# A change to a kernel

A Trainium2 kernel in raw Bass. Each change is traced through the code before it is run; then its result is given, and at the end why.

## The inputs

From the reference program:

~~~python
kernel_name = 'mk_conv_preact_d4_conv_nchw8_r4_8d78a8'
~~~

The reference program's inputs, by name, type and shape:

~~~text
x: float32 [4, 8, 256, 256]
L0_conv_weight: float32 [8, 8, 3, 3]
L0_conv_bias: float32 [8]
L1_conv_weight: float32 [8, 8, 3, 3]
L1_conv_bias: float32 [8]
L2_conv_w1: float32 [8, 256, 1024]
L2_conv_b1: float32 [8, 1024]
L2_conv_w2: float32 [8, 1024, 256]
L2_conv_b2: float32 [8, 256]
L3_conv_weight: float32 [8, 8, 3, 3]
L3_conv_bias: float32 [8]
~~~

## The kernel

This version passes the check below.

~~~python
from contextlib import ExitStack
import concourse.bass as bass
from concourse import mybir
ALU = mybir.AluOpType
ACT = mybir.ActivationFunctionType
F32 = mybir.dt.float32
F16 = mybir.dt.float16
U32 = mybir.dt.uint32
ds = bass.ds
P = 128
NB, NC, NH, NW = 4, 8, 256, 256
R = 8
W2 = 2
HALF_P = NC * R
NT = NH // R
NJ = NW // W2
IMG = NT * NJ
CH = 512
NCH = IMG // CH
TC = CH // NJ
NPR = NCH // 2
QUAD = 4
NQ = NCH // QUAD
PITCH = NJ + 2
GROUP = 2 * R * W2
EPS = 1e-5
NE, NF = 8, 1024
LAST = NE - 2
ENDING = ((LAST, 0, LAST), (LAST + 1, 0, LAST + 1), (LAST, 1, LAST + 2), (LAST + 1, 1, LAST + 3))
FT = NF // P
DH = W2
NPAIR = NB // 2
TT = 2 * NT
XS, WS, HS = 64.0, 256.0, 16.0
HK = 48
KH = HK + 1
ABOVE, BELOW, THIRD, DEAL = 0, 1, 2, 3
SIDE, EDGE, CWN = P, P + HALF_P, P + 2 * HALF_P
RING = 5
G_RING = 4
G2_BANK, TR_BANK, STAT_BANK = 4, 6, 5
L3_BANKS = (1, 2, 3, 0, 4)
WARM_UP = 8
WARM_TILES = 14
THIRDS_BY_ACT = ((0, 0), (11, 0), (11, 1),)
RSTD_STEPS = 3
HALO_HALF = 128
X0_CUTS = (0, 3, 5, 7, 8)
PRODUCTS = ((0, 0), (1, 0), (0, 1))
def pieces(g):
    if g == 0:
        return [(0, 1), (1, 1), (2, 2), (4, 1), (5, 1), (6, 2)]
    return [(0, 2), (2, 2), (4, 1), (5, 1), (6, 2)]
PIECES = [(g, i, n) for g in range(12) for i, n in pieces(g)]
PIECE_OF = {(g, i + k): m for m, (g, i, n) in enumerate(PIECES) for k in range(n)}
FIRST_PIECE = {g: PIECE_OF[g, 0] for g in range(12)}
ORDER = [("c", g, i) for g in range(8) for i in range(NCH)]
ORDER += [("y", b, i) for b in range(3) for i in range(NCH)]
ORDER += [("c", 8, i) for i in range(QUAD)] + [("y", 3, 0), ("y", 3, 1)]
ORDER += [("c", 8, i) for i in range(QUAD, NCH)] + [("y", 3, i) for i in range(2, NCH)]
ORDER += [("c", g, i) for g in range(9, 12) for i in range(NCH)]
X_NEW_AT = {k: n + 1 for n, k in enumerate(ORDER)}
PREPARED = {(6, 0, 1): (0, 1), (6, QUAD, 0): (2, 3), (6, QUAD, 1): (4, 5),
            (7, 0, 0): (6, 7), (7, 0, 1): (8, 9), (7, QUAD, 0): (10, 11),
            (7, QUAD, 1): (12, 13, 14, 15)}
def stat_of_step(g):
    return g if g < 8 else g + 4
def image_of_step(g):
    return g % 4
SLOTS = 3
SLOT = [g % SLOTS for g in range(8)] + [g % SLOTS for g in range(4)]
HAD = [max((f for f in range(g) if SLOT[f] == SLOT[g]), default=None) for g in range(12)]
USES = [SLOT[:g].count(SLOT[g]) for g in range(12)]
def bass_program(nc, x, consts, ones, cw, w1, w2, out):
    ctx = ExitStack()
    def at(name, offset, shape, dt):
        return nc.alloc_sbuf_tensor_at(name, shape, dt, offset=offset)
    def sem(name):
        return nc.alloc_semaphore(name)
    base = (nc.sbuf_base + 31) // 32 * 32
    X_OFF = base
    XY_OFF = X_OFF + NB * IMG * 4
    XN_OFF = XY_OFF + NB * IMG * 4
    XN_SLOT = 2 * NT * PITCH * 2
    HALO_OFF = XN_OFF + 2 * XN_SLOT
    CW_OFF = HALO_OFF + 2 * XN_SLOT
    SCR_OFF = CW_OFF + 3 * 2 * CWN * 2
    C_OFF = SCR_OFF + 2 * 2 * CH * 4
    X = at("X", X_OFF, [P, NB * IMG], F32)
    XT = at("XT", XY_OFF, [P, NPAIR, TT, DH, NC, 2, R], F16)
    YT = at("YT", XY_OFF, [P, NPAIR, TT, DH, NC, R], F32)
    XN = [at(f"XN{s}", XN_OFF + s * XN_SLOT, [P, 2, NT, PITCH], F16) for s in range(2)]
    HALO = [at(f"HALO{s}", HALO_OFF + s * XN_SLOT, [P, 2, NT, PITCH], F16) for s in range(2)]
    THIRD_OFF = XY_OFF + 3 * IMG * 4 - 2 * XN_SLOT
    XN.append(at("XN2", THIRD_OFF, [P, 2, NT, PITCH], F16))
    HALO.append(at("HALO2", THIRD_OFF + XN_SLOT, [P, 2, NT, PITCH], F16))
    HID = [at(f"HID{p}", XN_OFF + p * XN_SLOT, [P, 2, FT, CH], F16) for p in range(NPAIR)]
    W1F = at("W1F", HALO_OFF, [P, DH * NF], F32)
    W1S = at("W1S", HALO_OFF + DH * NF * 4, [P, 2, DH * NF], F16)
    W2F = at("W2F", HALO_OFF + XN_SLOT, [P, FT * NW], F32)
    W2S = at("W2S", HALO_OFF + XN_SLOT + FT * NW * 4, [P, 2, FT * NW], F16)
    PRE = at("PRE", XY_OFF + 3 * IMG * 4, [P, NCH, CH], F32)
    PRE3 = at("PRE3", XN_OFF + XN_SLOT, [P, NCH, CH], F32)
    CWF = at("CWF", XY_OFF, [P, 3, CWN], F32)
    CWT = at("CWT", CW_OFF, [P, 2, 3, CWN], F16)
    SCR = at("SCR", SCR_OFF, [P, 2, 2 * CH], F32)
    o = C_OFF
    CONST = at("CONST", o, [P, 2 * P + (FT + DH) * NE], F32); o += (2 * P + (FT + DH) * NE) * 4
    ST = at("ST", o, [P, 4, NCH, 6], F32); o += 4 * NCH * 6 * 4
    MV = at("MV", o, [P, 16, 2], F32); o += 16 * 2 * 4
    SM = at("SM", o, [P, 16, 5], F32); o += 16 * 5 * 4
    SC = at("SC", o, [P, 16, 2], F32); o += 16 * 2 * 4
    RS = at("RS", o, [P, 8], F32); o += 32
    assert o <= nc.sbuf_usable_end, (o, nc.sbuf_usable_end)
    IDF, GRP, BT = CONST[:, 0:P], CONST[:, P:2 * P], CONST[:, 2 * P:]
    HALF = RS[:, 2:3]
    PS = nc.alloc_psum_tensor("PS", [P, 8 * CH], F32)
    def bank(k, p0=0, p1=P):
        if isinstance(k, int):
            return PS[p0:p1, k * CH:(k + 1) * CH]
        return PS[p0:p1, ds(k * CH, CH)]
    def conv_bank(q):
        return q % RING if q < 8 * NCH else L3_BANKS[(q - 8 * NCH) % RING]
    def stat_psum(n, col):
        k = 0 if n == 13 else STAT_BANK
        return PS[:, k * CH + col:k * CH + col + 1]
    def pre(m):
        return PRE[:, m % NCH] if m < 3 * NCH else PRE3[:, m % NCH]
    def xt_part(m, part):
        b, j = m // NCH, m % NCH
        tt = (b % 2) * NT + j * TC
        return XT[:, b // 2, tt:tt + TC, :, :, part, :].rearrange("p t h c r -> p (t h c) r")
    def tr_bank(m):
        return bank(TR_BANK + m % 2).rearrange("p (k r) -> p k r", r=R)
    def yt_part(e, p, dh):
        if isinstance(e, int):
            return YT[:, p, :, dh, e, :]
        return YT[:, p, :, dh, ds(e, 1), :].rearrange("p t e r -> p t (e r)")
    def x_chunk(b, i, n=1):
        return X[:, b * IMG + i * CH:b * IMG + (i + n) * CH]
    x0_in = [sem(f"x0_in{k}") for k in range(4)]
    x1_in = [sem(f"x1_in{k}") for k in range(2)]
    x2_in, x3_in = sem("x2_in"), sem("x3_in")
    cst_in, cw_in = sem("cst_in"), sem("cw_in")
    ones_in = [sem(f"ones_in{s}") for s in range(SLOTS)]
    halo_a = [sem(f"halo_a{s}") for s in range(SLOTS)]
    halo_b = [sem(f"halo_b{s}") for s in range(SLOTS)]
    w1_in, w2_in = sem("w1_in"), sem("w2_in")
    out_done = sem("out_done")
    half_ok = sem("half_ok")
    pads_ok = [sem(f"pads_ok{s}") for s in range(SLOTS)]
    zero_ok = [sem(f"zero_ok{s}") for s in range(SLOTS)]
    cw_hi, cw_whole, cw_ok = sem("cw_hi"), sem("cw_whole"), sem("cw_ok")
    bn_ok = sem("bn_ok")
    mv_ok = sem("mv_ok")
    mean_mm = sem("mean_mm")
    dev_ok = sem("dev_ok")
    spread_ok = sem("spread_ok")
    var_mm = sem("var_mm")
    var_ok = sem("var_ok")
    rstd_ok = sem("rstd_ok")
    norm_ok = sem("norm_ok")
    xn_ok = sem("xn_ok")
    hi_ok = sem("hi_ok")
    lo_ok = sem("lo_ok")
    cross_mm = sem("cross_mm")
    conv_mm = sem("conv_mm")
    x_new = sem("x_new")
    pre_ok = sem("pre_ok")
    pre_mm = sem("pre_mm")
    xt_hi = sem("xt_hi")
    xt_lo = sem("xt_lo")
    w1_hi, w1_ok = sem("w1_hi"), sem("w1_ok")
    w2_hi, w2_ok = sem("w2_hi"), sem("w2_ok")
    g1_mm = sem("g1_mm")
    gelu_ok = sem("gelu_ok")
    hid_hi, hid_ok = sem("hid_hi"), sem("hid_ok")
    g2_mm = sem("g2_mm")
    yt_ok = sem("yt_ok")
    ty_mm = sem("ty_mm")
    def shifted_rows(queue, s, rows, src_rows, by, t0, nt, shift, signal):
        run = (nt - 1) * PITCH + NJ
        src = XN[s][src_rows].rearrange("p k t j -> p k (t j)")
        n = src.shape[0]
        dst = HALO[s][rows:rows + DEAL * (n - 1) + 1:DEAL].rearrange("p k t j -> p k (t j)")
        f = (t0 + by) * PITCH + 1 + shift
        queue.dma_start(dst[:, :, t0 * PITCH:t0 * PITCH + run], src[:, :, f:f + run]
                        ).then_inc(signal, 16)
    def neighbours(t0, t1):
        return ((0, R - 1, -1, max(t0, 1), t1), (1, 0, 1, t0, min(t1, NT - 1)))
    def halo_columns(queue, s, t0, t1, signal):
        for below, row, by, u0, u1 in neighbours(t0, t1):
            for half in range(2):
                shifted_rows(queue, s, half * HALF_P + (BELOW if below else ABOVE),
                             slice(row, P, R), by, u0, u1 - u0, 0, signal)
    def halo_thirds(queue, s, t0, t1, signal):
        for below, row, by, u0, u1 in neighbours(t0, t1):
            for half in range(2):
                w = 1 - half
                shifted_rows(queue, s, half * HALF_P + THIRD + DEAL * NC * below,
                             slice(w * HALF_P + row, (w + 1) * HALF_P, R),
                             by, u0, u1 - u0, -1 if w == 1 else 1, signal)
    block = ctx.enter_context(nc.Block())
    @block.sync
    def _(sp):
        def load_image(b, t0, t1, signal):
            sp.dma_start(X[:, b * IMG + t0 * NJ:b * IMG + t1 * NJ], x[b][:, t0 * NJ:t1 * NJ]
                         ).then_inc(signal, 16)
        for k in range(4):
            load_image(0, TC * X0_CUTS[k], TC * X0_CUTS[k + 1], x0_in[k])
        for k in range(2):
            load_image(1, k * NT // 2, (k + 1) * NT // 2, x1_in[k])
        load_image(2, 0, NT, x2_in)
        load_image(3, 0, NT, x3_in)
        def halos(g):
            s = SLOT[g]
            if HAD[g] is not None:
                sp.wait_ge(conv_mm, 2 * NCH * (HAD[g] + 1))
            sp.wait_ge(pads_ok[s], 1 if g < 8 else 2)
            sp.wait_ge(zero_ok[s], 2 if g < 8 else 4)
            sp.wait_ge(lo_ok, PIECE_OF[g, QUAD] + 1)
            halo_columns(sp, s, 0, NT // 2, halo_a[s])
            if (g, 0) not in THIRDS_BY_ACT:
                halo_thirds(sp, s, 0, NT // 2, halo_a[s])
            sp.wait_ge(lo_ok, PIECE_OF[g, NCH - 1] + 1)
            halo_columns(sp, s, NT // 2, NT, halo_b[s])
            if (g, 1) not in THIRDS_BY_ACT:
                halo_thirds(sp, s, NT // 2, NT, halo_b[s])
        def load_ones(s):
            rows = HALO[s][HK:HK + HALF_P + 1:HALF_P, 0].rearrange("p t j -> p (t j)")
            sp.wait_ge(zero_ok[s], 4)
            sp.dma_start(rows, ones).then_inc(ones_in[s], 16)
        def load_w1(e):
            if e > 0:
                sp.wait_ge(w1_ok, e)
            sp.dma_start(W1F[:], w1[e if e < NE else e - 2]).then_inc(w1_in, 16)
        def load_w2(e):
            if e > 0:
                sp.wait_ge(w2_ok, e)
            sp.dma_start(W2F[:], w2[e if e < NE else e - 2]).then_inc(w2_in, 16)
        for g in range(8):
            halos(g)
        sp.wait_ge(conv_mm, 2 * NCH * 7)
        load_w1(0)
        sp.wait_ge(conv_mm, 2 * NCH * 8)
        load_w2(0)
        for e in range(1, NE + 2):
            load_w1(e)
            load_w2(e)
        for g in range(8, 12):
            if g < 8 + SLOTS:
                load_ones(SLOT[g])
            halos(g)
        for i in range(NCH):
            sp.wait_ge(x_new, X_NEW_AT["c", 11, i])
            sp.dma_start(out[NB - 1][:, i * CH:(i + 1) * CH], x_chunk(NB - 1, i)
                         ).then_inc(out_done, 16)
        sp.wait_ge(out_done, 16 * (NPR * (NB - 1) + NCH))
    @block.gpsimd
    def _(pool):
        def zero_halo(s, nth):
            for k, p0 in enumerate((0, HALF_P)):
                pool.memset(HALO[s][p0:p0 + HK, :, 0:NT:NT - 1], 0.0).then_inc(zero_ok[s], 1)
                pool.wait_ge(zero_ok[s], 2 * nth + k + 1)
        def zero_pads(s, nth):
            pool.memset(XN[s][:, :, :, 0:PITCH:PITCH - 1], 0.0).then_inc(pads_ok[s], 1)
            pool.wait_ge(pads_ok[s], nth + 1)
        def scale_and_bias(n):
            pool.wait_ge(var_ok, 2 * (n + 1))
            r0, t = RS[:, 0:1], RS[:, 1:2]
            pool.tensor_tensor(r0, SM[:, n, 2:3], HALF, ALU.pow).then_inc(rstd_ok, 1)
            pool.wait_ge(rstd_ok, RSTD_STEPS * n + 1)
            pool.tensor_scalar(t, r0, r0, SM[:, n, 4:5], ALU.mult, ALU.mult).then_inc(rstd_ok, 1)
            pool.wait_ge(rstd_ok, RSTD_STEPS * n + 2)
            pool.tensor_scalar(SC[:, n, 0:1], t, 1.5 * XS, r0, ALU.add, ALU.mult
                               ).then_inc(rstd_ok, 1)
            pool.wait_ge(rstd_ok, RSTD_STEPS * n + 3)
            pool.tensor_tensor(SC[:, n, 1:2], SM[:, n, 3:4], SC[:, n, 0:1], ALU.mult
                               ).then_inc(norm_ok, 1)
        def low_part(m):
            g, i, n = PIECES[m]
            s = SLOT[g]
            pool.wait_ge(xn_ok, m + 1)
            pool.wait_ge(hi_ok, m + 1)
            rows = slice(i * TC, (i + n) * TC)
            pool.tensor_tensor(XN[s][:, 1, rows, 1:NJ + 1],
                               SCR[:, m % 2, 0:n * CH].rearrange("p (t j) -> p t j", j=NJ),
                               XN[s][:, 0, rows, 1:NJ + 1], ALU.subtract).then_inc(lo_ok, 1)
        def low_parts(g, first=0, last=None):
            for k in range(len(pieces(g)))[first:last]:
                low_part(FIRST_PIECE[g] + k)
        def pre_chunk(m):
            b, j = m // NCH, m % NCH
            if NCH <= m < 3 * NCH:
                pool.wait_ge(pre_mm, m - NCH + 1)
            if m == 3 * NCH:
                pool.wait_ge(conv_mm, 2 * NCH * 8)
            pool.wait_ge(norm_ok, 8 + b + 1)
            pool.tensor_scalar(pre(m), x_chunk(b, j), SC[:, 8 + b, 0:1], SC[:, 8 + b, 1:2],
                               ALU.mult, ALU.add).then_inc(pre_ok, 1)
        pool.memset(HALF, -0.5).then_inc(half_ok, 1)
        pool.wait_ge(half_ok, 1)
        for s in range(SLOTS):
            zero_halo(s, 0)
            zero_pads(s, 0)
        pool.wait_ge(cw_hi, 1)
        pool.wait_ge(cw_whole, 1)
        pool.tensor_tensor(CWT[:, 1].rearrange("p l k -> p (l k)"), SCR[:, 0, 0:3 * CWN],
                           CWT[:, 0].rearrange("p l k -> p (l k)"), ALU.subtract
                           ).then_inc(cw_ok, 1)
        scale_and_bias(0)
        low_parts(0, 0, 4)
        scale_and_bias(1)
        low_parts(0, 4)
        low_parts(1, 0, 2)
        scale_and_bias(2)
        low_parts(1, 2)
        for g in range(2, 8):
            low_parts(g, 0, 3)
            scale_and_bias(g + 1)
            low_parts(g, 3)
        for j in range(NCH):
            pre_chunk(j)
        for b in range(1, NB):
            scale_and_bias(8 + b)
            for j in range(NCH):
                pre_chunk(NCH * b + j)
        pool.wait_ge(g1_mm, NE * NPAIR * FT)
        zero_halo(0, 1)
        pool.wait_ge(g2_mm, 4 * (NE - 1) + 2)
        zero_pads(0, 1)
        scale_and_bias(12)
        low_parts(8)
        pool.wait_ge(g2_mm, 4 * NE)
        zero_halo(1, 1)
        zero_pads(1, 1)
        scale_and_bias(13)
        low_parts(9)
        pool.wait_ge(ty_mm, 3 * NCH)
        zero_halo(2, 1)
        zero_pads(2, 1)
        for g in range(10, 12):
            scale_and_bias(g + 4)
            low_parts(g)
    @block.scalar
    def _(act):
        act.dma_start(CONST[:], consts).then_inc(cst_in, 16)
        act.dma_start(CWF[:].rearrange("p l k -> p (l k)"), cw).then_inc(cw_in, 16)
        for s in range(SLOTS):
            rows = HALO[s][HK:HK + HALF_P + 1:HALF_P, 0].rearrange("p t j -> p (t j)")
            act.wait_ge(zero_ok[s], 2)
            act.dma_start(rows, ones).then_inc(ones_in[s], 16)
        act.wait_ge(half_ok, 1)
        act.activation(RS[:, 3:4], HALF, ACT.Gelu)
        def normalise_piece(m):
            g, i, n = PIECES[m]
            s, b, k = SLOT[g], image_of_step(g), stat_of_step(g)
            src = x_chunk(b, i, n)
            act.activation(XN[s][:, 0, i * TC:(i + n) * TC, 1:NJ + 1],
                           src.rearrange("p (t j) -> p t j", j=NJ), ACT.Identity,
                           bias=SC[:, k, 1:2], scale=SC[:, k, 0:1]).then_inc(hi_ok, 1)
            if m >= 2:
                act.wait_ge(lo_ok, m - 1)
            act.activation(SCR[:, m % 2, 0:n * CH], src, ACT.Identity,
                           bias=SC[:, k, 1:2], scale=SC[:, k, 0:1]).then_inc(xn_ok, 1)
        def slot_free(g):
            act.wait_ge(norm_ok, stat_of_step(g) + 1)
            if HAD[g] is not None:
                s, f = SLOT[g], HAD[g]
                act.wait_ge(conv_mm, 2 * NCH * (f + 1))
                act.wait_ge(halo_a[s], HALO_HALF * USES[g])
                act.wait_ge(halo_b[s], HALO_HALF * USES[g])
            if g == 8:
                act.wait_ge(hid_ok, NE * NPAIR * FT)
            if g in (8, 9):
                act.wait_ge(g2_mm, 4 * (NE - 1) + 2 * (g - 7))
            if g == 10:
                act.wait_ge(ty_mm, 3 * NCH)
        def normalise(g):
            slot_free(g)
            for k in range(len(pieces(g))):
                normalise_piece(FIRST_PIECE[g] + k)
        def xt_high(m):
            act.wait_ge(pre_mm, m + 1)
            act.copy(xt_part(m, 0), tr_bank(m)).then_inc(xt_hi, 1)
        def split_high(src, dst, landed, made, e):
            act.wait_ge(landed, 16 * e + 16)
            act.activation(dst[:, 0], src[:], ACT.Copy, scale=WS).then_inc(made, 1)
        def gelu(e, ft, a):
            act.wait_ge(g1_mm, a + 1)
            act.activation(SCR[:, ft % 2, 0:CH], bank(ft % G_RING), ACT.Gelu,
                           bias=BT[:, ds(e * FT + ft, 1)], scale=1.0 / (XS * WS)
                           ).then_inc(gelu_ok, 1)
        def first_hidden():
            for ft in range(FT):
                if ft == 0:
                    act.wait_ge(lo_ok, FIRST_PIECE[8])
                elif ft >= 2:
                    act.wait_ge(hid_ok, ft - 1)
                gelu(0, ft, ft)
                xt_high(2 * NCH + ft)
                if ft == 3:
                    split_high(W2F, W2S, w2_in, w2_hi, 0)
        def hidden(e, p):
            for ft in range(FT):
                act.wait_ge(hid_ok, e * 16 + p * FT + (ft - 1))
                gelu(e, ft, e * 16 + p * FT + ft)
        def next_w1(e):
            act.wait_ge(g1_mm, e * 16)
            split_high(W1F, W1S, w1_in, w1_hi, e)
        def result(e, p, dh):
            act.wait_ge(g2_mm, e * 4 + (p * DH + dh + 1))
            act.activation(
                yt_part(e, p, dh),
                bank(G2_BANK + dh).rearrange("p (t r) -> p t r", r=R),
                ACT.Identity, bias=BT[:, ds(e * DH + (NE * FT + dh), 1)],
                scale=1.0 / (HS * WS)).then_inc(yt_ok, 1)
        def results(e):
            for p in range(NPAIR):
                for dh in range(DH):
                    result(e, p, dh)
        act.wait_ge(cw_in, 16)
        act.activation(CWT[:, 0], CWF[:], ACT.Copy, scale=WS).then_inc(cw_hi, 1)
        act.activation(SCR[:, 0, 0:3 * CWN], CWF[:].rearrange("p l k -> p (l k)"), ACT.Copy,
                       scale=WS).then_inc(cw_whole, 1)
        act.wait_ge(cst_in, 16)
        act.wait_ge(cw_ok, 1)
        slot_free(0)
        for k in range(5):
            normalise_piece(k)
        act.wait_ge(lo_ok, PIECE_OF[0, QUAD] + 1)
        halo_thirds(act, 0, 0, NT // 2, halo_a[0])
        normalise_piece(5)
        for g in range(1, 8):
            normalise(g)
        for m in range(2 * NCH):
            xt_high(m)
            if m == NCH + 1:
                split_high(W1F, W1S, w1_in, w1_hi, 0)
        first_hidden()
        for j in range(NCH):
            xt_high(3 * NCH + j)
            if j == NCH // 2:
                result(0, 0, 0)
        result(0, 0, 1)
        hidden(0, 1)
        next_w1(1)
        result(0, 1, 0)
        result(0, 1, 1)
        def expert(e):
            act.wait_ge(g2_mm, e * 4)
            split_high(W2F, W2S, w2_in, w2_hi, e)
            with act.Fori(0, NPAIR) as p:
                hidden(e, p)
        with act.Fori(1, LAST) as e:
            expert(e)
            next_w1(e + 1)
            results(e)
        def ending_hidden(k):
            e, p, load = ENDING[k]
            act.wait_ge(g2_mm, 4 * LAST + 2 * k)
            split_high(W2F, W2S, w2_in, w2_hi, load)
            for ft in range(FT):
                a = 16 * LAST + FT * k + ft
                act.wait_ge(hid_ok, a - 1)
                gelu(e, ft, a)
                if p == 1:
                    act.wait_ge(gelu_ok, a + 1)
                    act.activation(HID[k % 2][:, 0, ft], SCR[:, ft % 2, 0:CH], ACT.Copy, scale=HS
                                   ).then_inc(hid_hi, 1)
            if k + 1 < len(ENDING):
                act.wait_ge(g1_mm, 16 * LAST + FT * (k + 1))
                split_high(W1F, W1S, w1_in, w1_hi, load + 1)
        def ending_result(k, dh):
            e, p, _ = ENDING[k]
            act.wait_ge(g2_mm, 4 * LAST + 2 * k + dh + 1)
            act.activation(
                yt_part(e, p, dh),
                bank(G2_BANK + dh).rearrange("p (t r) -> p t r", r=R),
                ACT.Identity, bias=BT[:, e * DH + NE * FT + dh:e * DH + NE * FT + dh + 1],
                scale=1.0 / (HS * WS)).then_inc(yt_ok, 1)
        for k in range(len(ENDING) - 1):
            ending_hidden(k)
            for dh in range(DH):
                ending_result(k, dh)
        ending_hidden(3)
        slot_free(8)
        normalise_piece(FIRST_PIECE[8])
        normalise_piece(FIRST_PIECE[8] + 1)
        ending_result(3, 0)
        normalise_piece(FIRST_PIECE[8] + 2)
        normalise_piece(FIRST_PIECE[8] + 3)
        ending_result(3, 1)
        normalise_piece(FIRST_PIECE[8] + 4)
        def store(b):
            for i in range(0, NCH, 2):
                act.wait_ge(x_new, X_NEW_AT["c", 8 + b, i + 1])
                act.dma_start(out[b][:, i * CH:(i + 2) * CH], x_chunk(b, i, 2)
                              ).then_inc(out_done, 16)
        def last_thirds(half):
            s = SLOT[11]
            act.wait_ge(pads_ok[s], 2)
            act.wait_ge(zero_ok[s], 4)
            act.wait_ge(conv_mm, 2 * NCH * (HAD[11] + 1))
            act.wait_ge(lo_ok, PIECE_OF[11, NCH - 1 if half else QUAD] + 1)
            halo_thirds(act, s, half * NT // 2, (half + 1) * NT // 2, (halo_a, halo_b)[half][s])
        for g in range(9, 11):
            normalise(g)
        store(0)
        slot_free(11)
        for k in range(4):
            normalise_piece(FIRST_PIECE[11] + k)
        last_thirds(0)
        normalise_piece(FIRST_PIECE[11] + 4)
        last_thirds(1)
        for b in range(1, NB - 1):
            store(b)
    @block.vector
    def _(dve):
        bn_count = [0]
        def stats_chunk(n, src, slot):
            dve.bn_stats(ST[:, n % 4, slot], src).then_inc(bn_ok, 1)
            bn_count[0] += 1
        def aggregate(n):
            dve.wait_ge(bn_ok, bn_count[0])
            dve.bn_aggr(MV[:, n], ST[:, n % 4].rearrange("p c s -> p (c s)")
                        ).then_inc(mv_ok, 1)
        def deviation(n):
            dve.wait_ge(mean_mm, n + 1)
            mean = stat_psum(n, 0)
            dve.tensor_tensor(SM[:, n, 0:1], MV[:, n, 0:1], mean, ALU.subtract
                              ).then_inc(dev_ok, 1)
            dve.tensor_scalar(SM[:, n, 3:4], mean, -1.0, None, ALU.mult).then_inc(dev_ok, 1)
            dve.wait_ge(dev_ok, 2 * n + 2)
            dve.scalar_tensor_tensor(out=SM[:, n, 1:2], in0=SM[:, n, 0:1],
                                     scalar=SM[:, n, 0:1], in1=MV[:, n, 1:2],
                                     op0=ALU.mult, op1=ALU.add).then_inc(spread_ok, 1)
        def variance(n):
            dve.wait_ge(var_mm, n + 1)
            dve.tensor_scalar(SM[:, n, 2:3], stat_psum(n, 1), EPS, None, ALU.add
                              ).then_inc(var_ok, 1)
            dve.tensor_scalar(SM[:, n, 4:5], stat_psum(n, 1), EPS, -0.5 * XS, ALU.add, ALU.mult
                              ).then_inc(var_ok, 1)
        def input_stats(b, i):
            if b == 0:
                if i in X0_CUTS:
                    dve.wait_ge(x0_in[X0_CUTS.index(i)], 16)
            elif b == 1:
                dve.wait_ge(x1_in[i // 4], 16)
            else:
                dve.wait_ge(x2_in if b == 2 else x3_in, 16)
            stats_chunk(b, x_chunk(b, i), i)
        def conv_update(g, i):
            q, xc = NCH * g + i, x_chunk(image_of_step(g), i)
            dve.wait_ge(conv_mm, 4 * (q // 2 + 1))
            dve.scalar_tensor_tensor(out=xc, in0=bank(conv_bank(q)), scalar=1.0 / (XS * WS),
                                     in1=xc, op0=ALU.mult, op1=ALU.add).then_inc(x_new, 1)
        def conv_stats(g, i):
            dve.wait_ge(x_new, X_NEW_AT["c", g, i])
            stats_chunk(4 + g, x_chunk(image_of_step(g), i), i)
        def xt_low(m):
            dve.wait_ge(xt_hi, m + 1)
            dve.tensor_tensor(xt_part(m, 1), tr_bank(m), xt_part(m, 0), ALU.subtract
                              ).then_inc(xt_lo, 1)
        def mlp_chunk(b, i):
            m = NCH * b + i
            xc = x_chunk(b, i)
            dve.wait_ge(ty_mm, m + 1)
            dve.tensor_tensor(xc, bank(TR_BANK + m % 2), xc, ALU.add).then_inc(x_new, 1)
            dve.wait_ge(x_new, X_NEW_AT["y", b, i])
            stats_chunk(12 + b, xc, i)
        def split_low(src, dst, landed, high, made, e):
            dve.wait_ge(landed, 16 * e + 16)
            dve.wait_ge(high, e + 1)
            dve.scalar_tensor_tensor(out=dst[:, 1], in0=src[:], scalar=WS, in1=dst[:, 0],
                                     op0=ALU.mult, op1=ALU.subtract).then_inc(made, 1)
        for i in range(NCH):
            input_stats(0, i)
        aggregate(0)
        deviation(0)
        variance(0)
        for i in range(NCH):
            input_stats(1, i)
        aggregate(1)
        for n in (1, 2):
            for i in range(NCH):
                input_stats(n + 1, i)
                if i == 0:
                    deviation(n)
                if i == 2:
                    variance(n)
            aggregate(n + 1)
        for g in range(8):
            for i in range(0, NCH, QUAD):
                for m in PREPARED.get((g, i, 0), ()):
                    xt_low(m)
                for k in range(QUAD):
                    conv_update(g, i + k)
                if i > 0:
                    variance(3 + g)
                for m in PREPARED.get((g, i, 1), ()):
                    xt_low(m)
                for k in range(QUAD):
                    conv_stats(g, i + k)
                if i == 0:
                    deviation(3 + g)
                if (g, i) == (7, 0):
                    split_low(W1F, W1S, w1_in, w1_hi, w1_ok, 0)
            aggregate(4 + g)
        def hidden(e, p, extra=None, first=False):
            if not first:
                dve.wait_ge(g2_mm, e * 4 + (2 * p - 2))
            for ft in range(FT):
                a = e * 16 + (p * FT + ft)
                dve.wait_ge(gelu_ok, a + 1)
                dve.tensor_scalar(HID[p][:, 0, ft], SCR[:, ft % 2, 0:CH], HS, None, ALU.mult
                                  ).then_inc(hid_hi, 1)
                dve.wait_ge(hid_hi, a + 1)
                dve.scalar_tensor_tensor(out=HID[p][:, 1, ft], in0=SCR[:, ft % 2, 0:CH],
                                         scalar=HS, in1=HID[p][:, 0, ft], op0=ALU.mult,
                                         op1=ALU.subtract).then_inc(hid_ok, 1)
                if extra is not None:
                    extra(ft)
        def next_w1(e):
            split_low(W1F, W1S, w1_in, w1_hi, w1_ok, e)
        def w2_parts(e):
            split_low(W2F, W2S, w2_in, w2_hi, w2_ok, e)
        def in_first(ft):
            xt_low(2 * NCH + ft)
            if ft == 3:
                deviation(11)
            if ft == 5:
                variance(11)
                w2_parts(0)
        hidden(0, 0, in_first, first=True)
        for j in range(NCH):
            xt_low(3 * NCH + j)
        dve.wait_ge(pre_mm, NB * NCH)
        hidden(0, 1, first=True)
        next_w1(1)
        with dve.Fori(1, LAST) as e:
            w2_parts(e)
            for p in range(NPAIR):
                hidden(e, p)
            next_w1(e + 1)
        def ending_hidden(k, extra=None):
            e, p, load = ENDING[k]
            dve.wait_ge(g2_mm, 4 * LAST + 2 * k - 2)
            for ft in range(FT):
                a = 16 * LAST + FT * k + ft
                if p == 0:
                    dve.wait_ge(gelu_ok, a + 1)
                    dve.tensor_scalar(HID[k % 2][:, 0, ft], SCR[:, ft % 2, 0:CH], HS, None,
                                      ALU.mult).then_inc(hid_hi, 1)
                dve.wait_ge(hid_hi, a + 1)
                dve.scalar_tensor_tensor(out=HID[k % 2][:, 1, ft], in0=SCR[:, ft % 2, 0:CH],
                                         scalar=HS, in1=HID[k % 2][:, 0, ft], op0=ALU.mult,
                                         op1=ALU.subtract).then_inc(hid_ok, 1)
                if extra is not None:
                    extra(ft)
            if k + 1 < len(ENDING):
                next_w1(load + 1)
        def in_third(ft):
            if ft in (4, 7):
                mlp_chunk(0, (4, 7).index(ft))
        def in_fourth(ft):
            if ft == 2:
                mlp_chunk(1, 2)
                variance(12)
            if ft in (4, 6):
                mlp_chunk(1, ft // 2 + 1)
        w2_parts(LAST)
        ending_hidden(0)
        w2_parts(LAST + 1)
        ending_hidden(1)
        w2_parts(LAST + 2)
        ending_hidden(2, in_third)
        for i in range(2, NCH):
            mlp_chunk(0, i)
        aggregate(12)
        mlp_chunk(1, 0)
        mlp_chunk(1, 1)
        deviation(12)
        w2_parts(LAST + 3)
        ending_hidden(3, in_fourth)
        for i in range(5, NCH):
            mlp_chunk(1, i)
        aggregate(13)
        deviation(13)
        variance(13)
        for i in range(NCH):
            mlp_chunk(2, i)
        aggregate(14)
        def last_updates(g, i, n):
            for k in range(QUAD):
                conv_update(g, i + k)
                if n is not None and k == 0:
                    deviation(n)
                if n is not None and k == 1:
                    variance(n)
        last_updates(8, 0, 14)
        mlp_chunk(3, 0)
        mlp_chunk(3, 1)
        last_updates(8, QUAD, None)
        for i in range(2, NCH):
            mlp_chunk(3, i)
        aggregate(15)
        for g in range(9, 12):
            for i in range(0, NCH, QUAD):
                last_updates(g, i, 15 if (g, i) == (9, 0) else None)
    @block.tensor
    def _(pe):
        def group_mean(n):
            pe.wait_ge(mv_ok, n + 1)
            if n == 12:
                pe.wait_ge(yt_ok, 4 * NE - 2)
            elif n == 13:
                pe.wait_ge(gelu_ok, NE * NPAIR * FT)
            elif n == 14:
                pe.wait_ge(yt_ok, 4 * NE)
            elif n >= 1:
                pe.wait_ge(var_ok, 2 * n)
            pe.matmul(stat_psum(n, 0), GRP, MV[:, n, 0:1], start=True, stop=True
                      ).then_inc(mean_mm, 1)
        def group_variance(n):
            pe.wait_ge(spread_ok, n + 1)
            pe.matmul(stat_psum(n, 1), GRP, SM[:, n, 1:2], start=True, stop=True
                      ).then_inc(var_mm, 1)
        def centre(g, i):
            s, l, q = SLOT[g], g // 4, NCH * g + i
            if 8 * NCH <= q < 8 * NCH + RING:
                pe.wait_ge(gelu_ok, NE * NPAIR * FT)
                if i == 3:
                    pe.wait_ge(var_ok, 2 * 14)
                if i == 4:
                    pe.wait_ge(yt_ok, 4 * NE)
            elif q >= RING:
                pe.wait_ge(x_new, X_NEW_AT["c", (q - RING) // NCH, (q - RING) % NCH])
            to, rows = bank(conv_bank(q)), slice(i * TC, (i + 1) * TC)
            for n, (part, w) in enumerate(((0, 0), (0, 1), (1, 0))):
                if n == 0:
                    pe.wait_ge(hi_ok, PIECE_OF[g, i] + 1)
                if n == 2:
                    pe.wait_ge(lo_ok, PIECE_OF[g, i] + 1)
                pe.matmul(to, CWT[:, w, l, 0:P], XN[s][:, part, rows, 1:NJ + 1],
                          start=(n == 0), stop=False)
        def sides(g, i, part, w, signal=None):
            s, l, k = SLOT[g], g // 4, conv_bank(NCH * g + i)
            rows, last = slice(i * TC, (i + 1) * TC), signal is conv_mm
            odd = pe.matmul(bank(k, HALF_P, P), CWT[0:HALF_P, w, l, SIDE:EDGE],
                            XN[s][0:HALF_P, part, rows, 2:NJ + 2], start=False, stop=last)
            even = pe.matmul(bank(k, 0, HALF_P), CWT[HALF_P:P, w, l, SIDE:EDGE],
                             XN[s][HALF_P:P, part, rows, 0:NJ], start=False, stop=last)
            if signal is not None:
                even.then_inc(signal, 1)
                odd.then_inc(signal, 1)
        def halo(g, i, part, w, signal=None):
            s, l, k = SLOT[g], g // 4, conv_bank(NCH * g + i)
            rows, last = slice(i * TC, (i + 1) * TC), signal is conv_mm
            kh = KH if part == 0 else HK
            even = pe.matmul(bank(k, 0, HALF_P), CWT[0:kh, w, l, EDGE:CWN],
                             HALO[s][0:kh, part, rows, 0:NJ], start=False, stop=last)
            odd = pe.matmul(bank(k, HALF_P, P), CWT[HALF_P:HALF_P + kh, w, l, EDGE:CWN],
                            HALO[s][HALF_P:HALF_P + kh, part, rows, 0:NJ],
                            start=False, stop=last)
            if signal is not None:
                even.then_inc(signal, 1)
                odd.then_inc(signal, 1)
        def tiles(g, i0):
            arrived = halo_a if i0 == 0 else halo_b
            pe.wait_ge(arrived[SLOT[g]], HALO_HALF * (USES[g] + 1))
            crossed = 2 * (NCH * g + i0)
            for a, b, signal in ((0, 1, cross_mm), (2, 3, cross_mm),
                                 (1, 0, conv_mm), (3, 2, conv_mm)):
                if signal is conv_mm:
                    crossed += 4
                    pe.wait_ge(cross_mm, crossed)
                for n, (part, w) in enumerate(PRODUCTS):
                    sides(g, i0 + a, part, w, signal if n == 2 else None)
                    halo(g, i0 + b, part, w, signal if n == 2 else None)
        def before_step(g):
            if g == 0:
                pe.wait_ge(cw_ok, 1)
            pe.wait_ge(pads_ok[SLOT[g]], 1 if g < 8 else 2)
            pe.wait_ge(zero_ok[SLOT[g]], 2 if g < 8 else 4)
            pe.wait_ge(ones_in[SLOT[g]], 16 if g < 8 else 32)
        def pre_transposes(m):
            pe.wait_ge(pre_ok, m + 1)
            if m >= 2:
                pe.wait_ge(xt_lo, m - 1)
            to = bank(TR_BANK + m % 2)
            for t in range(TC):
                mm = pe.transpose(to[:, t * P:(t + 1) * P],
                                  pre(m)[:, t * NJ:(t + 1) * NJ], IDF)
            mm.then_inc(pre_mm, 1)
        def result_transposes(b, i):
            m = NCH * b + i
            if m < 2:
                pe.wait_ge(xt_lo, NB * NCH)
                pe.wait_ge(yt_ok, 4 * NE - 4)
            else:
                pe.wait_ge(x_new, X_NEW_AT["y", (m - 2) // NCH, (m - 2) % NCH])
            if b >= 2:
                pe.wait_ge(yt_ok, 4 * NE)
            to = bank(TR_BANK + m % 2)
            for t in range(TC):
                tt = (b % 2) * NT + i * TC + t
                mm = pe.transpose(to[:, t * NJ:(t + 1) * NJ],
                                  YT[:, b // 2, tt].rearrange("p h c r -> p (h c r)"), IDF)
            mm.then_inc(ty_mm, 1)
        def hidden(e, p, between=None, part_of_end=None):
            for ft in range(FT):
                if part_of_end is None:
                    a, load = e * 16 + (p * FT + ft), e
                else:
                    a, load = 16 * LAST + FT * part_of_end + ft, ENDING[part_of_end][2]
                if isinstance(e, int) and a < G_RING:
                    pe.wait_ge(x_new, X_NEW_AT["c", 7, NCH - G_RING + a])
                else:
                    pe.wait_ge(gelu_ok, a - (G_RING - 1))
                if ft == 0:
                    pe.wait_ge(w1_ok, load + 1)
                    if isinstance(e, int) and e == 0:
                        pe.wait_ge(xt_lo, 2 * NCH * (p + 1))
                n = 0
                for h in range(DH):
                    for part, w in ((0, 0), (1, 0), (0, 1)):
                        if isinstance(e, int):
                            rhs = XT[:, p, :, h, e, part, :]
                        else:
                            rhs = XT[:, p, :, h, ds(e, 1), part, :].rearrange(
                                "p t e r -> p t (e r)")
                        mm = pe.matmul(
                            bank(ft % G_RING),
                            W1S[:, w, h * NF + ft * P:h * NF + (ft + 1) * P],
                            rhs, start=(n == 0), stop=(n == 3 * DH - 1))
                        n += 1
                mm.then_inc(g1_mm, 1)
                if between is not None:
                    between(ft)
        def output(e, p, h, between=None, part_of_end=None):
            k = p * DH + h
            if part_of_end is None:
                done, ready, load, slot = e * 4 + k, e * 16 + p * FT, e, p
            else:
                done, ready = 4 * LAST + 2 * part_of_end + h, 16 * LAST + FT * part_of_end
                load, slot = ENDING[part_of_end][2], part_of_end % 2
            if isinstance(e, int) and 4 * e + k < 2:
                pe.wait_ge(var_ok, 2 * 12)
            else:
                pe.wait_ge(yt_ok, done - 1)
            if part_of_end == 3 and h == 1:
                pe.wait_ge(var_ok, 2 * 13)
            for ft in range(FT):
                if h == 0:
                    pe.wait_ge(hid_ok, ready + (ft + 1))
                if ft == 0 and h == 0:
                    pe.wait_ge(w2_ok, load + 1)
                for part, w in ((0, 0), (1, 0), (0, 1)):
                    mm = pe.matmul(bank(G2_BANK + h),
                                   W2S[:, w, ft * NW + h * P:ft * NW + (h + 1) * P],
                                   HID[slot][:, part, ft],
                                   start=(ft == 0 and part == 0 and w == 0),
                                   stop=(ft == FT - 1 and w == 1))
                if between is not None:
                    if ft == FT - 1:
                        mm.then_inc(g2_mm, 1)
                    between(ft)
            if between is None:
                mm.then_inc(g2_mm, 1)
        def expert(e):
            for p in range(NPAIR):
                hidden(e, p)
            for p in range(NPAIR):
                for h in range(DH):
                    output(e, p, h)
        pe.wait_ge(cst_in, 16)
        group_mean(0)
        group_variance(0)
        for _ in range(WARM_UP):
            pe.matmul(PS[:, 0:P], GRP, IDF, start=True, stop=True)
        for g in range(8):
            before_step(g)
            for i in range(0, NCH, QUAD):
                for k in range(QUAD):
                    centre(g, i + k)
                    if (g, i, k) in ((0, 0, 1), (0, 0, 3)):
                        group_mean((k + 1) // 2)
                        group_variance((k + 1) // 2)
                        for _ in range(WARM_TILES // 2):
                            pe.matmul(bank(TR_BANK), CWT[:, 0, 0, 0:P], XN[0][:, 0, 0:TC, 1:NJ + 1],
                                      start=True, stop=True)
                if i > 0:
                    group_mean(3 + g)
                for m in PREPARED.get((g, i, 0), ()):
                    pre_transposes(m)
                tiles(g, i)
                if i > 0:
                    group_variance(3 + g)
                for m in PREPARED.get((g, i, 1), ()):
                    pre_transposes(m)
        def in_first_hidden(ft):
            pre_transposes(2 * NCH + ft)
            if ft == 3:
                group_mean(11)
            if ft == 5:
                group_variance(11)
        def in_first_output(ft):
            steps = [2, 4, 5, 7, 9, 10, 12, 13]
            if h * FT + ft in steps:
                pre_transposes(3 * NCH + steps.index(h * FT + ft))
        hidden(0, 0, in_first_hidden)
        for h in range(DH):
            output(0, 0, h, in_first_output)
        hidden(0, 1)
        for h in range(DH):
            output(0, 1, h)
        with pe.Fori(1, LAST) as e:
            expert(e)
        def in_third_hidden(ft):
            if ft in (4, 7):
                result_transposes(0, (4, 7).index(ft))
        def in_third_output(ft):
            m = 2 + (h * FT + ft) // 2
            if ft % 2:
                result_transposes(m // NCH, m % NCH)
        def in_fourth_hidden(ft):
            if ft == 0:
                group_mean(12)
            if ft in (2, 4, 6):
                result_transposes(1, 1 + ft // 2)
            if ft == 2:
                group_variance(12)
        def in_fourth_output(ft):
            if h == 0 and ft in (1, 3, 5):
                result_transposes(1, 5 + ft // 2)
            if h == 1 and ft == 2:
                group_mean(13)
            if h == 1 and ft == 5:
                group_variance(13)
        between = ((None, None), (None, None), (in_third_hidden, in_third_output),
                   (in_fourth_hidden, in_fourth_output))
        for k, (e, p, _) in enumerate(ENDING):
            hidden(e, p, between[k][0], k)
            for h in range(DH):
                output(e, p, h, between[k][1], k)
        def results(b, first, last):
            for i in range(first, last + 1):
                result_transposes(b, i)
        def last_centres(g, i, n):
            if n is not None:
                group_mean(n)
            for k in range(QUAD):
                centre(g, i + k)
                if n is not None and k == 0:
                    group_variance(n)
        results(2, 0, 1)
        before_step(8)
        last_centres(8, 0, None)
        results(2, 2, 5)
        tiles(8, 0)
        results(2, 6, 7)
        last_centres(8, QUAD, 14)
        results(3, 0, 1)
        tiles(8, QUAD)
        results(3, 2, 5)
        before_step(9)
        last_centres(9, 0, None)
        results(3, 6, 7)
        tiles(9, 0)
        last_centres(9, QUAD, 15)
        tiles(9, QUAD)
        for g in range(10, 12):
            before_step(g)
            for i in range(0, NCH, QUAD):
                last_centres(g, i, None)
                tiles(g, i)
    ctx.close()
CONVS = ("L0", "L1", "L3")
def conv_bands(np, weights, biases):
    bands = np.zeros((3, P, CWN), np.float32)
    for l in range(3):
        taps = weights[l].transpose(1, 2, 3, 0)
        centre = np.zeros((W2, NC, R, W2, NC, R), np.float32)
        side = np.zeros((W2, NC, R, NC, R), np.float32)
        for ro in range(R):
            for ri in range(max(0, ro - 1), min(R, ro + 2)):
                for wo in range(W2):
                    for wi in range(W2):
                        centre[wi, :, ri, wo, :, ro] = taps[:, ri - ro + 1, wi - wo + 1]
                side[0, :, ri, :, ro] = taps[:, ri - ro + 1, 2]
                side[1, :, ri, :, ro] = taps[:, ri - ro + 1, 0]
        edge = np.zeros((W2, HALF_P, NC, R), np.float32)
        for wo in range(W2):
            for below in range(2):
                ro, ky = (R - 1, 2) if below else (0, 0)
                for wi in range(W2):
                    r0 = (BELOW if below else ABOVE) + DEAL * NC * wi
                    edge[wo, r0:r0 + DEAL * NC:DEAL, :, ro] = taps[:, ky, wi - wo + 1]
                r0 = THIRD + DEAL * NC * below
                edge[wo, r0:r0 + DEAL * NC:DEAL, :, ro] = taps[:, ky, 2 * wo]
            edge[wo, HK] = biases[l][:, None]
        bands[l, :, 0:P] = centre.reshape(P, P)
        bands[l, :, SIDE:EDGE] = side.reshape(P, HALF_P)
        bands[l, :, EDGE:CWN] = edge.reshape(P, HALF_P)
    return bands.transpose(1, 0, 2).reshape(P, 3 * CWN)
def kernel(**inputs):
    import concourse.bacc as bacc
    import numpy as np
    from concourse.bass_utils import run_bass_kernel_spmd
    nc = bacc.Bacc("TRN2", target_bir_lowering=False, num_devices=1)
    given = {name: np.asarray(a) for name, a in inputs.items()}
    arrays = {}
    tiled = given["x"].reshape(NB, NC, NT, R, NJ, W2)
    arrays["x"] = tiled.transpose(0, 5, 1, 3, 2, 4).reshape(NB, P, IMG)
    same = np.arange(P) % HALF_P // (2 * R)
    group = np.where(same[:, None] == same[None, :], np.float32(1.0 / GROUP), np.float32(0.0))
    b1 = given["L2_conv_b1"].reshape(NE * FT, P).transpose(1, 0)
    b2 = given["L2_conv_b2"].reshape(NE, NJ, DH).transpose(1, 0, 2).reshape(P, NE * DH)
    arrays["consts"] = np.concatenate([np.eye(P, dtype=np.float32), group, b1, b2], 1)
    arrays["conv_bands"] = conv_bands(np, [given[f"{l}_conv_weight"] for l in CONVS],
                                      [given[f"{l}_conv_bias"] for l in CONVS])
    arrays["ones"] = np.full((W2, NT * PITCH), XS, np.float16)
    arrays["w1"] = given["L2_conv_w1"].reshape(NE, P, DH * NF)
    w2 = given["L2_conv_w2"].reshape(NE, FT, P, NJ, DH)
    arrays["w2"] = w2.transpose(0, 2, 1, 4, 3).reshape(NE, P, FT * NW)
    arrays = {name: np.ascontiguousarray(a) for name, a in arrays.items()}
    t = {name: nc.dram_tensor(name, a.shape, F16 if name == "ones" else F32,
                              kind="ExternalInput").ap() for name, a in arrays.items()}
    out = nc.dram_tensor("out", (NB, P, IMG), F32, kind="ExternalOutput").ap()
    bass_program(nc, t["x"], t["consts"], t["ones"], t["conv_bands"], t["w1"], t["w2"], out)
    y = np.asarray(run_bass_kernel_spmd(nc, [arrays], core_ids=[0]).results[0]["out"])
    y = y.reshape(NB, W2, NC, R, NT, NJ).transpose(0, 2, 4, 3, 5, 1)
    return np.ascontiguousarray(y.reshape(NB, NC, NH, NW))
~~~

## The check

Each version is built for the chip and then run in the instruction-level simulator with its race detector on. The run must end, and the outputs must be finite and agree with the reference within bounds. A version can fail by a data race, a semaphore race, a deadlock, NaN or inf, wrong values, a read of memory that it has not written, or a refusal by the build. The simulator fills memory that was never written with NaN and refuses most reads of bytes that still belong to an earlier tile. The race detector takes semaphore waits and drains, with what follows from them, as order. Queue order serves between TensorE's matmuls and transposes, except in the row-tile case below; on another engine it does not order a compute instruction's write after an earlier compute instruction's read, whatever the distance. It also counts as data races, when nothing orders them, two engines on one PSUM bank and 32-partition quadrant, reads included; two matmuls from different row tiles of one tiling mode into one bank and quadrant; and two Pool instructions in which different Q7 cores both read or both write the same 16 partitions, the cores being counted from each operand's start partition. A wait on an engine's compute instruction covers its earlier compute instructions. Most reads of SBUF or PSUM bytes last written under another tensor's name are refused, padding included.

## Change 1, to the kernel above

~~~diff
--- before.py
+++ after.py
@@ -60,9 +60,9 @@
 ORDER += [("c", 8, i) for i in range(QUAD, NCH)] + [("y", 3, i) for i in range(2, NCH)]
 ORDER += [("c", g, i) for g in range(9, 12) for i in range(NCH)]
 X_NEW_AT = {k: n + 1 for n, k in enumerate(ORDER)}
-PREPARED = {(6, 0, 1): (0, 1), (6, QUAD, 0): (2, 3), (6, QUAD, 1): (4, 5),
-            (7, 0, 0): (6, 7), (7, 0, 1): (8, 9), (7, QUAD, 0): (10, 11),
-            (7, QUAD, 1): (12, 13, 14, 15)}
+PREPARED = {(6, 0, 2): (0, 1), (6, QUAD, 1): (2, 3), (6, QUAD, 2): (4, 5),
+            (7, 0, 1): (6, 7), (7, 0, 2): (8, 9), (7, QUAD, 0): (10, 11),
+            (7, QUAD, 1): (12, 13), (7, QUAD, 2): (14, 15)}
 def stat_of_step(g):
     return g if g < 8 else g + 4
 def image_of_step(g):
@@ -398,8 +398,12 @@
                 elif ft >= 2:
                     act.wait_ge(hid_ok, ft - 1)
                 gelu(0, ft, ft)
+                if ft >= FT // 2:
+                    act.wait_ge(gelu_ok, ft + 1)
+                    act.activation(HID[0][:, 0, ft], SCR[:, ft % 2, 0:CH], ACT.Copy, scale=HS
+                                   ).then_inc(hid_hi, 1)
                 xt_high(2 * NCH + ft)
-                if ft == 3:
+                if ft == 1:
                     split_high(W2F, W2S, w2_in, w2_hi, 0)
         def hidden(e, p):
             for ft in range(FT):
@@ -592,29 +596,34 @@
             aggregate(n + 1)
         for g in range(8):
             for i in range(0, NCH, QUAD):
-                for m in PREPARED.get((g, i, 0), ()):
-                    xt_low(m)
+                for place in range(2):
+                    for m in PREPARED.get((g, i, place), ()):
+                        xt_low(m)
                 for k in range(QUAD):
                     conv_update(g, i + k)
                 if i > 0:
                     variance(3 + g)
-                for m in PREPARED.get((g, i, 1), ()):
+                elif g >= 6:
+                    deviation(3 + g)
+                for m in PREPARED.get((g, i, 2), ()):
                     xt_low(m)
-                for k in range(QUAD):
-                    conv_stats(g, i + k)
-                if i == 0:
-                    deviation(3 + g)
                 if (g, i) == (7, 0):
                     split_low(W1F, W1S, w1_in, w1_hi, w1_ok, 0)
+                else:
+                    for k in range(0 if g < 7 else -QUAD, QUAD):
+                        conv_stats(g, i + k)
+                if i == 0 and g < 6:
+                    deviation(3 + g)
             aggregate(4 + g)
         def hidden(e, p, extra=None, first=False):
             if not first:
                 dve.wait_ge(g2_mm, e * 4 + (2 * p - 2))
             for ft in range(FT):
                 a = e * 16 + (p * FT + ft)
-                dve.wait_ge(gelu_ok, a + 1)
-                dve.tensor_scalar(HID[p][:, 0, ft], SCR[:, ft % 2, 0:CH], HS, None, ALU.mult
-                                  ).then_inc(hid_hi, 1)
+                if extra is None or ft < FT // 2:
+                    dve.wait_ge(gelu_ok, a + 1)
+                    dve.tensor_scalar(HID[p][:, 0, ft], SCR[:, ft % 2, 0:CH], HS, None, ALU.mult
+                                      ).then_inc(hid_hi, 1)
                 dve.wait_ge(hid_hi, a + 1)
                 dve.scalar_tensor_tensor(out=HID[p][:, 1, ft], in0=SCR[:, ft % 2, 0:CH],
                                          scalar=HS, in1=HID[p][:, 0, ft], op0=ALU.mult,
@@ -627,11 +636,12 @@
             split_low(W2F, W2S, w2_in, w2_hi, w2_ok, e)
         def in_first(ft):
             xt_low(2 * NCH + ft)
+            if ft == 2:
+                deviation(11)
             if ft == 3:
-                deviation(11)
-            if ft == 5:
+                w2_parts(0)
+            if ft == 4:
                 variance(11)
-                w2_parts(0)
         hidden(0, 0, in_first, first=True)
         for j in range(NCH):
             xt_low(3 * NCH + j)
@@ -884,6 +894,9 @@
             for i in range(0, NCH, QUAD):
                 for k in range(QUAD):
                     centre(g, i + k)
+                    if k == 1:
+                        for m in PREPARED.get((g, i, 0), ()):
+                            pre_transposes(m)
                     if (g, i, k) in ((0, 0, 1), (0, 0, 3)):
                         group_mean((k + 1) // 2)
                         group_variance((k + 1) // 2)
@@ -892,18 +905,18 @@
                                       start=True, stop=True)
                 if i > 0:
                     group_mean(3 + g)
-                for m in PREPARED.get((g, i, 0), ()):
+                for m in PREPARED.get((g, i, 1), ()):
                     pre_transposes(m)
                 tiles(g, i)
                 if i > 0:
                     group_variance(3 + g)
-                for m in PREPARED.get((g, i, 1), ()):
+                for m in PREPARED.get((g, i, 2), ()):
                     pre_transposes(m)
         def in_first_hidden(ft):
             pre_transposes(2 * NCH + ft)
-            if ft == 3:
+            if ft == 2:
                 group_mean(11)
-            if ft == 5:
+            if ft == 4:
                 group_variance(11)
         def in_first_output(ft):
             steps = [2, 4, 5, 7, 9, 10, 12, 13]
~~~

### Trace

1. Hunks in order.
 - PREPARED: three places per half step (0, 1, 2) instead of two. Transposes 0..15, which use banks 6 and 7, are redistributed over these places, touching `pre_mm`, `xt_hi`, `xt_lo`.
 - ACT `first_hidden`: for ft 4..7 ACT writes `HID[0][:, 0, ft]` from SCR and increments `hid_hi`. The W2F split moves from ft 3 to ft 1 (`w2_hi`).
 - DVE conv loop: places 0 and 1 before the updates. `deviation(3 + g)` for g >= 6 moves right after the updates, place 2 comes after it, and step 7's statistics all move to its second half.
 - DVE `hidden`: the high write is skipped for ft >= 4 when `extra` is given.
 - DVE `in_first`: `deviation(11)` at 2, `w2_parts(0)` at 3, `variance(11)` at 4.
 - PE conv loop: place 0 is issued inside the centre loop at k == 1, place 1 before `tiles`, place 2 at the end. Mean and variance of 11 move to ft 2 and 4.

2. PREPARED coverage. The values are (0,1), (2,3), (4,5), (6,7), (8,9), (10,11), (12,13), (14,15): all of 0..15, in order. PE issues them as place 0 (k==1), 1, 2, and DVE runs places 0, 1, then 2, so both engines keep m ascending. ACT runs `xt_high(m)` in order after `normalise(7)`, unchanged. Counts agree: no transpose is lost or doubled.

3. Step 7 statistics. At (7,0) DVE takes the `split_low` branch and skips `conv_stats`. At (7,4), `range(0 if g < 7 else -QUAD, QUAD)` gives k = -4..3, so i+k = 0..7. Eight `bn_stats` into ST[:, 3, 0..7], and `bn_count` is counted in program order. `aggregate(11)` sees all of them. No gap.

4. Step 6, with the early deviation: can it cycle with PE? DVE at (6,0) updates chunks 0..3, then `deviation(9)` waits `mean_mm` >= 10. PE at (6,0) has no place 0 or 1; it runs `tiles(6,0)`, then place 2: `pre_transposes(0)` and (1), which skip the `xt_lo` wait because m < 2. They need `pre_ok` >= 1 and 2, from Pool. Pool's `pre_chunk` needs `norm_ok` >= 9, i.e. `scale_and_bias(8)`, which follows `variance(8)` at (5,4). Pool reaches it after `low_parts(7, 0, 3)`, then runs `low_parts(7, 3)` before `pre_chunk(0)`. Those pieces need ACT's `normalise(7)`, whose `slot_free(7)` waits `conv_mm` for HAD[7] = 4, `norm_ok` >= 8 and halo semaphores of step 4. Step 7's image is 3, updated in step 3 long before. `norm_ok` >= 8 needs `variance(7)` at (4,4). All are earlier than step 6, so this is free.
 PE then runs `centre(6,4..7)`: the last waits for x_new of q-5 = (6,2), already updated by DVE before its deviation. PREPARED (6,QUAD,0) is absent, so `group_mean(9)` follows, waiting `mv_ok` >= 10 (aggregate(9) at the end of step 5) and `var_ok` >= 18 (variance(8)). It issues, and `deviation(9)` returns. DVE then does `xt_low(0)`, `xt_low(1)`. Step 6 is live here.

5. Rest of step 6. PE place 1: `pre_transposes(2)` waits `xt_lo` >= 1, (3) waits >= 2. DVE performs xt_low(0) and (1) after deviation(9), with nothing further needed from PE beyond transposes 0 and 1. Place 2 is (4,5), which wait `xt_lo` >= 3 and 4. DVE at (6,4) does xt_low(2), (3) before its updates; PE has issued transposes 2 and 3 before `tiles(6,4)`. Fine. `variance(9)` waits `var_mm` from `group_variance(9)` after `tiles(6,4)`, and that needs no later DVE work than xt_low(1). Fine.

6. Step 7, first half. PE at (7,0): centres 0 and 1, (7,0,0) absent, centres 2 and 3, place 1: `pre_transposes(6)`, (7), waiting `xt_lo` >= 5 and 6. DVE provides 4 and 5 at the end of (6,4), before its statistics and `aggregate(10)`. Then `tiles(7,0)`, then place 2: transposes 8 and 9, waiting `xt_lo` >= 7 and 8, i.e. xt_low(6), (7), which DVE does first at (7,0). Live.

7. Step 7, second half on PE: i = 4. k=0: `centre(7,4)`; k=1: `centre(7,5)`, then at `if k == 1` the place 0 transposes, `(7, QUAD, 0): (10, 11)`. `pre_transposes(10)`: `if m >= 2: pe.wait_ge(xt_lo, m - 1)`, so it waits `xt_lo` >= 9. Nine increments means xt_low(0)..xt_low(8) are done. Only after these and centres 6 and 7 does PE reach `group_mean(3 + g)` = group_mean(10).

8. The same time on DVE. At (7,0): xt_low(6), (7); conv_update(7,0..3); then `elif g >= 6: deviation(3 + g)` = deviation(10), opening with `dve.wait_ge(mean_mm, n + 1)` = 11. Only then `for m in PREPARED.get((g, i, 2), ())`: xt_low(8), xt_low(9). So `xt_lo` stands at 8 (0..7) while DVE waits.

9. Is there another source of either count? `mean_mm` is incremented only in `group_mean`, once per n in order 0, 1, 2, 3, ...; before group_mean(10) it is 10 (n = 0..9). `xt_lo` is incremented only in `xt_low`, on DVE. So PE waits for 9 with 8 present, and DVE waits for 11 with 10 present. Each increment lies behind the other's wait in its own stream. A wait at the head of an engine's stream holds what follows; the PE's reorder described by the Trainium skill's TensorE page pulls only LDWEIGHTS forward, never a matmul past an earlier one. The cycle does not depend on timing. Before the change, xt_low(8), (9) and `deviation(10)` did not meet this way: place 0's transposes preceded the mean too, but xt_low(8), (9) stood before `conv_stats` and the deviation.

10. Remaining places, briefly. In `first_hidden`, ACT's high write at ft 4 follows only `hid_ok` >= 3, which covers DVE's ft 0..2. DVE's own `hid_hi` increment for ft 3 is not ordered before ACT's for ft 4, so the wait `hid_hi` >= 4 could be met by ACT's increment: a possible semaphore race. It lies in the expert phase, whose first hidden block waits `x_new` of (7,4..7), after step 7.
 The W2 split at ft 1 waits `w2_in`, loaded after `conv_mm` of step 7. `w2_parts(0)` waits `w2_hi` >= 1, met at ACT ft 1. `deviation(11)` at 2 meets group_mean(11) at PE ft 2, after `pre_transposes(18)`, which needs `xt_lo` >= 17, given at DVE ft 0. No cycle there.

11. Weighing. The stop in step 7 is certain on every schedule: PE at transpose 10, DVE at deviation(10). It is met before the expert phase, so the `hid_hi` race is never reached. New operands (ACT writing fp16 into SBUF HID from SCR) are legal, so no build refusal is expected. The forecast is a deadlock.

Verdict before the run: it deadlocks (chance of passing: 3 in 100).

### Result

The version deadlocked.

~~~text
DeadlockException: Deadlock detected!
simulate(): machine quiescent with 28 timeline(s) still parked — deadlock:
  core 0 I-1014: parked on SemWait { wait: SyncWait { sync_type: semaphore, id: 148, ant_name: Some("pre_mm"), wait_mode: sem_ge_imm, wait_value: Some(11), wait_reg: None }, receive_overhead_ns: 8 }
  core 0 I-2005: parked on SemWait { wait: SyncWait { sync_type: semaphore, id: 134, ant_name: Some("mean_mm"), wait_mode: sem_ge_imm, wait_value: Some(11), wait_reg: None }, receive_overhead_ns: 7 }
[cut]
~~~

## Trying a fix

Steps 7 to 9 found it: `mean_mm` 11 is DVE's `deviation(10)`; `pre_mm` 11 is ACT's `xt_high(10)`, starved by PE's transpose 10. The cut hides PE's line. DVE must run `xt_low(8)` and `xt_low(9)` first. Step 10's `hid_hi` race needs its own wait.

~~~diff
--- before.py
+++ after.py
@@ -400,4 +400,5 @@
                 gelu(0, ft, ft)
                 if ft >= FT // 2:
+                    act.wait_ge(hid_hi, ft)
                     act.wait_ge(gelu_ok, ft + 1)
                     act.activation(HID[0][:, 0, ft], SCR[:, ft % 2, 0:CH], ACT.Copy, scale=HS
@@ -604,8 +605,8 @@
                 if i > 0:
                     variance(3 + g)
-                elif g >= 6:
-                    deviation(3 + g)
                 for m in PREPARED.get((g, i, 2), ()):
                     xt_low(m)
+                if i == 0 and g >= 6:
+                    deviation(3 + g)
                 if (g, i) == (7, 0):
                     split_low(W1F, W1S, w1_in, w1_hi, w1_ok, 0)
~~~

With `xt_lo` at 10 before `deviation(10)`, PE passes transposes 10 and 11 and issues `group_mean(10)`. In step 6, transposes 0 and 1 need nothing from `deviation(9)`. ACT's new wait puts its `hid_hi` increments behind DVE's four; those need only GELU tiles up to 3 and `group_mean(11)`, so no new cycle appears. A hidden memory race in the moved statistics or W2 split remains the main risk, and looks small. Chance of passing: 88 in 100.

The patched version passed the check.

The run bears out the swap in step 7; the patched version was not run on a chip. It cures the cycle, but `deviation(9)` now also follows `xt_low(0)` and `xt_low(1)`, which step 6 did not need. No run tested the `hid_hi` hunk alone. "The cut hides PE's line" guesses at left-out lines. "Need only GELU tiles up to 3 and `group_mean(11)`" is false: `xt_low(16)` to `xt_low(18)` also wait for `xt_hi`.

## Why change 1 failed

The rule comes from the code: each of the two counts has one source, and each source stands behind the other engine's wait. Before the change two orders protected these lines: PE issued `group_mean(3 + g)` ahead of the place 0 transposes, and DVE ran the later `xt_low` calls ahead of the deviation. A chip would hang too, since the Trainium skill lists an unsatisfiable set of semaphore waits as a cause of hangs.

The trace in hindsight. Steps 7 to 9 decided it, and their counts hold when recounted. One statement is false: step 9's last sentence says that before the change place 0's transposes preceded the mean too, but there PE issued `group_mean(3 + g)` before them, and the change reversed that order. The forecast does not rest on it.

The result agrees with the trace on the place: step 6 is live, step 7 is not.

Step 10's suspicion, the `hid_hi` race at ft 4, was not reached in the failing version. By the code, `hid_ok` at 3 covers only ft 0 to 2, so DVE's `hid_hi` increment for ft 3 was unordered with ACT's. The patched version does not have it: `act.wait_ge(hid_hi, ft)`, 4 at that ft, puts ACT's increment after the four that DVE's wait counts. At ft 5 to 7 the same wait adds little, since ACT's own earlier increments complete its count.

To carry over. When instructions that wait or signal are moved in an engine's stream, write the streams that they connect in order around each move. Check that no two engines each wait for a count whose increment stands behind the other's wait. A wait of one engine on the other whose increments come is no deadlock in itself; a closed cycle stops both.
